# A change to a kernel

A Trainium2 kernel in raw Bass. Each change is traced through the code before it is run; then its result is given, and at the end why.

## The inputs

From the reference program:

~~~python
kernel_name = 'mk_gnn_ffn_d1_gnn_r8_b5e63f'
~~~

The reference program's inputs, by name, type and shape:

~~~text
x: float32 [6250, 512]
src: int32 [100000]
dst: int32 [100000]
L0_gnn_Wq: float32 [512, 512]
L0_gnn_Wk: float32 [512, 512]
L0_gnn_Wv: float32 [512, 512]
L0_gnn_Wo: float32 [512, 512]
L0_gnn_ln1_g: float32 [512]
L0_gnn_ln1_b: float32 [512]
L0_gnn_ln2_g: float32 [512]
L0_gnn_ln2_b: float32 [512]
L0_gnn_W1: float32 [512, 256]
L0_gnn_b1: float32 [256]
L0_gnn_W2: float32 [256, 512]
L0_gnn_b2: float32 [512]
~~~

## The kernel

This version passes the check below. Parts that the changes do not touch are left out, as marked.

~~~python
from contextlib import ExitStack
import concourse.bass as bass
from concourse import mybir
from concourse.alu_op_type import AluOpType as ALU
F32, F32R, BF16, I32 = mybir.dt.float32, mybir.dt.float32r, mybir.dt.bfloat16, mybir.dt.int32
ACT = mybir.ActivationFunctionType
X_AXIS = mybir.AxisListType.X
P = 128
NODES, DM, HEADS, DFF, EDGES = 6250, 512, 8, 256, 100000
DK = DM // HEADS
KC = DM // P
FC = DFF // P
# ... lines 13 to 18 left out
CHUNKS = P // HEADS
# ... lines 20 to 31 left out
MARK, OP_SHL, OP_SHR, ALU_LO, AX_CARRY_LO, OUTPUT_LO, LANES = 0, 16 + 23, 16 + 24, 64, 96, 128, 16
READ_COLS = ((MARK, 1), (OP_SHL, 2), (ALU_LO, AX_CARRY_LO + LANES - ALU_LO))
U_COLS = sum(width for _, width in READ_COLS)
def past(eng, sem, value):
    if isinstance(value, int) and value <= 0:
        return
    eng.wait_ge(sem, value)
# ... lines 39 to 72 left out
def constants(nc, c):
    with ExitStack() as ctx:
# ... lines 75 to 79 left out
        def _(pool):
            pool.iota(c["iota_i"][:, :], pattern=[[1, P]], base=0, channel_multiplier=0).then_inc(lanes_written, 1)
            pool.memset(c["ident"][:, :], 0.0).then_inc(zeros_set, 1)
# ... lines 83 to 85 left out
            pool.affine_select(out=c["ident"][:, :], in_=c["ident"][:, :], compare_op=ALU.not_equal, fill=1.0,
                               base=0, pattern=[[-1, P]], channel_multiplier=1).then_inc(diag_set, 1)
        @block.vector
        def _(dve):
# ... lines 90 to 92 left out
            dve.tensor_copy(c["ident_b"][:, :], c["ident"][:, :]).then_inc(lanes_cast, 1)
def phase0_walk(nc, c, edge_table, last_dst, flags_dram, weights):
    with ExitStack() as ctx:
# ... lines 96 to 113 left out
        at = 3 * KC * DM
# ... lines 115 to 124 left out
        w = c["q"][:, 0:3 * KC * DM].rearrange("p (j n) -> p j n", j=3)
# ... lines 126 to 130 left out
        ps_t = pl.ps("ps_t", [P, 4, P])
# ... lines 132 to 137 left out
        def _(sp):
            sp.dma_start(last_i[:, :], last_dst).then_inc(last_in, 16)
            for j in range(3):
                sp.dma_start(w[:, j, :].rearrange("p (c n) -> p c n", c=KC),
# ... lines 142 to 148 left out
        def _(pool):
# ... lines 150 to 154 left out
            for b in range(STEP_BLOCKS):
                pool.indirect_dma_start(out=edges_i[:, b, :], out_offset=None, in_=edge_table,
                                        in_offset=bass.IndirectOffsetOnAxis(ap=edge_tile_i[:, b:b + 1], axis=0)
                                        ).then_inc(block_in[b], 16)
        @block.vector
        def _(dve):
# ... lines 161 to 172 left out
            dve.tensor_reduce(ended[:, :], below[:, :], axis=X_AXIS, op=ALU.add).then_inc(counted, 1)
            dve.wait_ge(counted, 2)
            dve.tensor_tensor(last_step[:, :], ended[:, :], tile_no[:, :], ALU.add).then_inc(counted, 1)
# ... lines 176 to 178 left out
            dve.tensor_tensor(edge_tile_f[:, :], step_col[:, :], ps_col[:, 0:STEP_BLOCKS], ALU.subtract).then_inc(counted, 1)
            dve.tensor_scalar(first_node[:, :], ps_col[:, 0:STEP_BLOCKS], float(P), None, ALU.mult).then_inc(counted, 1)
# ... lines 181 to 183 left out
            for b in range(STEP_BLOCKS):
# ... lines 185 to 189 left out
                dve.tensor_scalar(local[:, :], edges[:, 1, :], first_node[:, b:b + 1], None, ALU.subtract).then_inc(made, 1)
                dve.tensor_tensor(differs[:, :, :], edges[:, 2:4, :], edges[:, 1:2, :].to_broadcast([P, 2, EDGE_TILE]),
# ... lines 192 to 195 left out
                dve.scalar_tensor_tensor(valid[:, :], local[:, :], float(P - 1), not_low[:, :], ALU.is_le,
                                         ALU.mult).then_inc(made, 1)
                dve.wait_ge(made, m + 5)
                dve.scalar_tensor_tensor(flags[:, b, 0, :], differs[:, 0, :], -BIG, valid[:, :], ALU.mult,
                                         ALU.mult).then_inc(kept, 1)
                dve.tensor_scalar(flags[:, b, 2, :], valid[:, :], -1.0, BIG, ALU.add, ALU.mult).then_inc(made, 1)
                dve.scalar_tensor_tensor(flags[:, b, 1, :], differs[:, 1, :], -BIG, valid[:, :], ALU.mult,
                                         ALU.mult).then_inc(kept, 1)
                dve.wait_ge(turned, b + 1)
                steps = slice(b * P, (b + 1) * P)
                dve.tensor_scalar(c["minus_local"][:, steps, :].rearrange("p s j -> p j s"), ps_t[:, 0:2, :], -1.0, None,
                                  ALU.mult).then_inc(kept, 1)
                dve.wait_ge(kept, 4 * b + 3)
                dve.tensor_copy(c["source"][:, steps, :].rearrange("p s j -> p j s"), ps_t[:, 2:4, :]).then_inc(kept, 1)
                dve.wait_ge(kept, 4 * b + 4)
                dve.tensor_copy(not_low[:, 0:1], valid[:, 0:1]).then_inc(made, 1)
            for j in range(3):
                dve.wait_ge(w_high, j + 1)
                high, low = weights[j][1]
                dve.tensor_tensor(low[:, :], w[:, j, :], high[:, :].bitcast(F32), ALU.subtract).then_inc(w_low, 1)
        @block.scalar
        def _(act):
            for j in range(3):
                act.wait_ge(w_in[j], 16)
                act.activation(weights[j][1][0][:, :], w[:, j, :], ACT.Copy).then_inc(w_high, 1)
        @block.tensor
        def _(pe):
# ... lines 223 to 231 left out
            for b in range(STEP_BLOCKS):
                past(pe, kept, 4 * b)
                pe.wait_ge(made, 7 * b + 2)
                for j in range(HALVES):
                    pe.transpose(ps_t[:, j, :], local[:, j * P:(j + 1) * P], c["ident"][:, :])
                for j in range(HALVES):
                    last = pe.transpose(ps_t[:, 2 + j, :], edges[:, 0, j * P:(j + 1) * P], c["ident"][:, :])
                last.then_inc(turned, 1)
def split_product(pe, out, high_a, low_a, high_b, low_b, pieces, first=0, last=None):
    last = pieces if last is None else last
    for k in range(first, last):
        pe.matmul(out, high_a(k), low_b(k), start=k == 0, stop=False)
        pe.matmul(out, low_a(k), high_b(k), start=False, stop=False)
        end = pe.matmul(out, high_a(k), high_b(k), start=False, stop=k == pieces - 1)
    return end
def phase1_project(nc, c, x, wq, wk, k_dram, hT_dram):
    with ExitStack() as ctx:
        pl = Place(nc, ctx)
        xt = c["edge_heads"][:, 0:4 * DM].rearrange("p (k n) -> p k n", n=DM)
# ... lines 251 to 257 left out
        ps_t = pl.ps("ps_hT", [P, 2, DM])
        ps_q = pl.ps("ps_q", [P, 2, DM])
        ps_k = pl.ps("ps_k", [P, 2, DM])
        x_in = pl.sems("x_in", 4)
        stats_ready, moments_ready, root_ready, rstd_ready, shift_ready = [
            pl.sem(n) for n in ("stats_r", "moments_r", "root_r", "rstd_r", "shift_r")]
        h_ready, h_turned, high_ready, low_ready = pl.sem("h_ready"), pl.sem("h_turned"), pl.sem("high_ready"), pl.sem("low_ready")
# ... lines 265 to 268 left out
        def _(sp):
            def turn(t):
                for i, k, r in t(0):
                    past(sp, h_ready, i - 3)
                    sp.dma_start(xt[:, k, :], x[bass.ds(i * P, P), :]).then_inc(x_in[k], 16)
                for i, k, r in t(3):
                    sp.wait_ge(low_ready, i + 1)
                    for part, tile in enumerate((hT_high, hT_low)):
                        sp.dma_start(hT_dram[bass.ds(i * P, P), part, :], tile[:, k % 2, :].bitcast(F32)).then_inc(h_out[k % 2], 16)
# ... lines 278 to 281 left out
        def _(dve):
            def turn(t):
                for i, k, r in t(0):
                    dve.wait_ge(x_in[k], (r + 1) * 16)
                    past(dve, moments_ready, i)
                    dve.bn_stats(stats[:, :], xt[:, k, :]).then_inc(stats_ready, 1)
# ... lines 288 to 291 left out
                for i, k, r in t(2):
# ... lines 293 to 295 left out
                    dve.tensor_tensor(hT_low[:, k % 2, :], ps_t[:, k % 2, :], hT_high[:, k % 2, :].bitcast(F32),
                                      ALU.subtract).then_inc(low_ready, 1)
                for i, k, r in t(0):
                    dve.wait_ge(root_ready, i + 1)
                    dve.reciprocal(c["ln0"][:, bass.ds(2 * i, 1)], root[:, :]).then_inc(rstd_ready, 1)
                    dve.wait_ge(rstd_ready, i + 1)
                    dve.scalar_tensor_tensor(c["ln0"][:, bass.ds(2 * i + 1, 1)], moments[:, 0:1], -1.0,
                                             c["ln0"][:, bass.ds(2 * i, 1)], ALU.mult, ALU.mult).then_inc(shift_ready, 1)
# ... lines 304 to 309 left out
        def _(act):
            def turn(t):
                for i, k, r in t(0):
                    act.wait_ge(moments_ready, i + 1)
                    past(act, rstd_ready, i)
                    act.activation(root[:, :], moments[:, 1:2], ACT.Sqrt, bias=c["eps"][:, :]).then_inc(root_ready, 1)
                for i, k, r in t(2):
# ... lines 317 to 319 left out
                    act.activation(hT_high[:, k % 2, :], ps_t[:, k % 2, :], ACT.Copy).then_inc(high_ready, 1)
                for i, k, r in t(0):
                    act.wait_ge(shift_ready, i + 1)
                    past(act, h_turned, i - 1)
                    act.activation(h[:, k % 2, :], xt[:, k, :], ACT.Identity, bias=c["ln0"][:, bass.ds(2 * i + 1, 1)],
                                   scale=c["ln0"][:, bass.ds(2 * i, 1)]).then_inc(h_ready, 1)
                for i, k, r in t(3):
                    act.wait_ge(q_done, i + 1)
                    act.activation(c["q"][:, bass.ds(i * DM, DM)], ps_q[:, k % 2, :], ACT.Copy).then_inc(q_kept, 1)
            turns(act, NODE_TILES, 4, 3, turn)
        @block.tensor
        def _(pe):
            def turn(t):
                for i, k, r in t(0):
                    pe.wait_ge(h_ready, i + 1)
                    past(pe, low_ready, i - 1)
                    for n in range(KC):
                        last = pe.transpose(ps_t[:, k % 2, n * P:(n + 1) * P], h[:, k % 2, n * P:(n + 1) * P], c["ident"][:, :])
                    last.then_inc(h_turned, 1)
                for i, k, r in t(1):
                    pe.wait_ge(low_ready, i + 1)
                    for ps, (high, low), done, kept in ((ps_q, wq, q_done, q_kept), (ps_k, wk, k_done, k_kept)):
                        past(pe, kept, i - 1)
                        split_product(pe, ps[:, k % 2, :],
                                      lambda n: hT_high[:, k % 2, n * P:(n + 1) * P], lambda n: hT_low[:, k % 2, n * P:(n + 1) * P],
                                      lambda n: high[:, n * DM:(n + 1) * DM], lambda n: low[:, n * DM:(n + 1) * DM],
                                      KC).then_inc(done, 1)
            turns(pe, NODE_TILES, 4, 1, turn)
        @block.gpsimd
        def _(pool):
            def turn(t):
                for i, k, r in t(0):
                    pool.wait_ge(k_kept, i + 1)
                    apart(pool)
                    pool.dma_start(k_dram[bass.ds(i * P, P), :], kt[:, k % 2, :]).then_inc(k_out[k % 2], 16)
# ... lines 355 to 361 left out
def make_onehots(act, c, far, onehot, far_ready, onehot_ready, free, turn, lag):
    def distance():
        for s, k, r in turn(lag):
            past(act, onehot_ready, s)
            for j in range(HALVES):
                last = act.activation(far[:, j, :], c["iota"][:, :], ACT.Abs,
                                      bias=c["minus_local"][:, bass.ds(s, 1), j:j + 1].rearrange("p s j -> p (s j)"))
            last.then_inc(far_ready, 1)
    def mark():
        for s, k, r in turn(lag):
            act.wait_ge(far_ready, s + 1)
            past(act, free, s - ONEHOTS + 1)
            act.activation(onehot[:, k % ONEHOTS, :, :], far[:, :, :], ACT.Relu, bias=1.0, scale=-1.0).then_inc(onehot_ready, 1)
    return distance, mark
def copy_index(act, c, ring, index_ready, gathered, turn):
    for s, k, r in turn(0):
        past(act, gathered[k % GATHERS], (use_of(k, r, RING, GATHERS) - RING // GATHERS + 1) * 32)
        act.activation(ring[:, k, :], c["source"][:, bass.ds(s, 1), :].rearrange("p s j -> p (s j)"),
                       ACT.Copy).then_inc(index_ready, 1)
def gather_rows(pool, table, rows, ring, index_ready, used, gathered):
    def turn(t):
        for s, k, r in t(0):
# ... lines 384 to 386 left out
            for j in range(HALVES):
                pool.indirect_dma_start(out=rows[:, k % GATHERS, j * DM:(j + 1) * DM], out_offset=None, in_=table,
                                        in_offset=bass.IndirectOffsetOnAxis(ap=ring[:, k, j:j + 1], axis=0)
                                        ).then_inc(gathered[k % GATHERS], 16)
    turns(pool, STEPS, RING, 0, turn)
def phase2_scores(nc, c, wv, k_dram, hT_dram, v_dram):
    with ExitStack() as ctx:
# ... lines 394 to 410 left out
        scores = c["edge_heads"].rearrange("p (h s j) -> p j h s", h=HEADS, j=HALVES)
# ... lines 412 to 415 left out
        def _(sp):
            def turn(t):
                for i, k, r in t(0):
                    past(sp, v_done, i)
                    for part in range(2):
                        sp.dma_start(hT[:, part, :].bitcast(F32), hT_dram[bass.ds(i * P, P), part, :]).then_inc(h_in, 16)
                for i, k, r in t(1):
                    sp.wait_ge(v_kept, i + 1)
                    sp.dma_start(v_dram[bass.ds(i * P, P), :], vt[:, :]).then_inc(v_out, 16)
# ... lines 425 to 427 left out
        def _(act):
            def turn(t):
                distance, mark = make_onehots(act, c, far, onehot, far_ready, onehot_ready, onehot_turned, t, 2)
                distance()
                for s, k, r in t(3):
                    act.wait_ge(onehot_turned, s + 1)
                    past(act, q_spread, s - 1)
                    act.activation(onehotT[:, k % 2, :, :], ps_oh[:, k % 2, 0:HALVES * P].rearrange("p (j e) -> p j e", j=HALVES),
                                   ACT.Copy).then_inc(onehotT_ready, 1)
                mark()
                copy_index(act, c, ring, index_ready, gathered, t)
                if t.k == V_KEPT_AT and t.early and not (isinstance(t.round, int) and t.round == 0):
                    act.wait_ge(v_done, t.round)
                    past(act, v_out, (t.round - 1) * 16)
                    act.activation(vt[:, :], ps_v[:, :], ACT.Copy).then_inc(v_kept, 1)
                for s, k, r in t(5):
                    act.wait_ge(prod_ready, s + 1)
                    for j in range(HALVES):
                        products = prod[:, k % PRODS, (j + 1) * DM - DK:(j + 1) * DM]
                        last = act.activation(products, products, ACT.Copy,
                                              accum_out=scores[:, j, HEADS - 1, bass.ds(s, 1)])
# ... lines 449 to 454 left out
        def _(dve):
            dve.memset(scores[:, :, :, STEPS:], 0.0).then_inc(pad_set, 1)
            def turn(t):
                for s, k, r in t(0):
# ... lines 459 to 462 left out
                    dve.tensor_tensor(prod[:, k % PRODS, :], rows[:, k % GATHERS, :], ps_q[:, k % 2, :],
                                      ALU.mult).then_inc(prod_ready, 1)
                for s, k, r in t(1):
                    dve.wait_ge(prod_ready, s + 1)
                    dve.tensor_reduce(scores[:, :, 0:HEADS - 1, bass.ds(s, 1)].rearrange("p j h s -> p j (h s)"),
                                      prod[:, k % PRODS, :].rearrange("p (j h d) -> p j h d", d=DK, j=HALVES)[:, :, 0:HEADS - 1, :],
                                      axis=X_AXIS, op=ALU.add).then_inc(scored, 1)
            turns(dve, STEPS, RING, 1, turn)
        @block.tensor
        def _(pe):
            tiles = []
            def turn(t):
# ... lines 475 to 482 left out
                for s, k, r in t(1):
# ... lines 484 to 486 left out
                    for j in range(HALVES):
                        last = pe.matmul(ps_q[:, k % 2, j * DM:(j + 1) * DM], onehotT[:, k % 2, j, :],
                                         c["q"][:, bass.ds(tile * DM, DM)], start=True, stop=True)
                    last.then_inc(q_spread, 1)
                if t.early and V_AT <= t.k < V_AT + KC:
# ... lines 492 to 495 left out
                    end = split_product(pe, ps_v[:, :], lambda m: hT[:, 0, m * P:(m + 1) * P], lambda m: hT[:, 1, m * P:(m + 1) * P],
                                        lambda m: wv[0][:, m * DM:(m + 1) * DM], lambda m: wv[1][:, m * DM:(m + 1) * DM],
                                        KC, n, n + 1)
                    if n == KC - 1:
                        end.then_inc(v_done, 1)
            turns(pe, STEPS, RING, 1, turn, split=NODE_TILES)
V_AT, V_KEPT_AT = 3, 3
def node_tiles_of_round(nc, eng, c, r, lag):
    _, tiles = nc.values_load_multi_w_load_instructions(
        c["node_tile"][0:1, bass.ds(r * RING + LEAD - lag, RING)], engines=[eng.engine], min_val=0, max_val=NODE_TILES - 1,
        skip_runtime_bounds_check_because="a count of up to NODE_TILES - 1 comparisons")
    return tiles
def phase3_softmax(nc, c, flags_dram):
    with ExitStack() as ctx:
        pl = Place(nc, ctx)
        seq = pl.sb("seq", [P, SEQ])
        nodes = c["q"]
        fwd, top = nodes[:, 0:SEQ], nodes[:, SEQ:2 * SEQ]
        third = nodes[:, 2 * SEQ:3 * SEQ].bitcast(BF16)
# ... lines 515 to 521 left out
        ps_t = pl.ps("ps_seq", [P, 2, 4, P])
# ... lines 523 to 539 left out
        def _(sp):
            for f, dst, sem in ((2, sink[:, :], sink_in), (0, starts, starts_in), (1, ends, ends_in)):
                for h in range(HEADS):
# ... lines 543 to 545 left out
        def _(dve):
# ... lines 547 to 550 left out
            dve.wait_ge(sink_in, 16 * HEADS)
            for g in range(groups):
                dve.wait_ge(turned, g + 1)
                cols = slice(g * 4 * P, (g + 1) * 4 * P)
                dve.tensor_tensor(seq[:, cols], ps_t[:, g % 2, :, :].rearrange("p a b -> p (a b)"), sink[:, cols],
                                  ALU.add).then_inc(sunk, 1)
            dve.wait_ge(sunk, groups)
            def scan(n, out, reset, data, through, reverse):
                step = -1 if reverse else 1
                o, k, a = out[:, ::step], reset[:, ::step], data[:, ::step]
                linked(dve.tensor_tensor_scan(o, k, a, -BIG, ALU.add, ALU.max))
# ... lines 562 to 568 left out
                shift = 0 if reverse else 2
                linked(dve.tensor_copy(rows[:, :, shift:shift + P], ps_last[:, :, :]))
# ... lines 571 to 577 left out
                linked(dve.tensor_tensor_scan(carry_row[:, ::step], rows[:, 1, r], rows[:, 0, r], -BIG, ALU.add, ALU.max))
# ... lines 579 to 581 left out
                linked(dve.tensor_tensor_scan(o, k, a, carry[:, :], ALU.add, ALU.max))
            dve.wait_ge(starts_in, 16 * HEADS)
            dve.wait_ge(crossings, 2)
            scan(0, fwd, starts, seq[:, :], crossed[:, 0:1], False)
            dve.wait_ge(ends_in, 16 * HEADS)
            scan(1, top, ends, fwd, crossed[:, 1:2], True)
            at["top"] = done[0]
            for cols in part:
                dve.tensor_tensor(seq[:, cols], seq[:, cols], top[:, cols], ALU.subtract).then_inc(less_max, 1)
        @block.scalar
        def _(act):
            act.wait_ge(starts_in, 16 * HEADS)
            act.activation(top, starts, ACT.Copy, accum_out=crossed[:, 0:1]).then_inc(crossings, 1)
            act.wait_ge(ends_in, 16 * HEADS)
            act.wait_ge(crossings, 1)
            act.activation(top, ends, ACT.Copy, accum_out=crossed[:, 1:2]).then_inc(crossings, 1)
            for n, cols in enumerate(part):
                act.wait_ge(less_max, n + 1)
                act.activation(seq[:, cols], seq[:, cols], ACT.Exp, scale=DK ** -0.5).then_inc(expd, 1)
            for g in range(groups):
                act.wait_ge(back_turned, g + 1)
                act.activation(columns[:, :, 4 * g:4 * g + 4],
                               ps_back[:, g % 2, :, :].rearrange("p q m -> p m q"), ACT.Copy).then_inc(back_kept, 1)
        @block.gpsimd
        def _(pool):
            pool.memset(nodes[:, 3 * SEQ:], 0.0).then_inc(cleared, 1)
            pool.wait_ge(scan_done, at["top"])
            pool.memset(fwd, 0.0).then_inc(cleared, 1)
            pool.memset(nodes[:, 2 * SEQ:3 * SEQ], 0.0).then_inc(cleared, 1)
# ... lines 611 to 613 left out
        def _(pe):
            for g in range(groups):
                past(pe, sunk, g - 1)
                for q in range(4):
                    end = pe.transpose(ps_t[:, g % 2, q, :], columns[:, :, 4 * g + q], c["ident"][:, :])
                end.then_inc(turned, 1)
            for n in range(2):
                pe.wait_ge(scan_done, at[n])
                for a in range(2):
                    end = pe.transpose(ps_last[:, a, :], last[:, a:a + 1], c["ident"][:, :])
                end.then_inc(last_turned, 1)
                pe.wait_ge(scan_done, at["row", n])
                pe.matmul(ps_carry[:, :], carry_row[:, :], c["ones"][0:1, 0:1], start=True, stop=True).then_inc(carry_turned, 1)
            for g in range(groups):
                pe.wait_ge(expd, (g + 1) * 4 * P * PARTS // SEQ + ((g + 1) * 4 * P * PARTS % SEQ > 0))
                past(pe, back_kept, g - 1)
                for q in range(4):
                    col = (4 * g + q) * P
                    end = pe.transpose(ps_back[:, g % 2, q, :], seq[:, col:col + P], c["ident"][:, :])
                end.then_inc(back_turned, 1)
def phase4_aggregate(nc, c, v_dram):
    with ExitStack() as ctx:
# ... lines 636 to 643 left out
        ps_z = pl.ps("ps_z", [P, SUMS, DM])[:, :, 0:HEADS]
# ... lines 645 to 649 left out
        nodes = c["q"]
        weights = c["edge_heads"].rearrange("p (h s j) -> p j h s", h=HEADS, j=HALVES)
# ... lines 652 to 663 left out
        def _(dve):
# ... lines 665 to 667 left out
            def turn(t):
                if t.k == 0:
                    tiles.append(node_tiles_of_round(nc, dve, c, t.round, LEAD))
                for s, k, r in t(0):
                    dve.wait_ge(gathered[k % GATHERS], (use_of(k, r, RING, GATHERS) + 1) * 32)
                    past(dve, summed, s - 3)
                    dve.tensor_tensor(prod[:, k % 4, :].rearrange("p (j h d) -> p j h d", d=DK, j=HALVES),
                                      rows[:, k % GATHERS, :].rearrange("p (j h d) -> p j h d", d=DK, j=HALVES),
                                      weights[:, :, :, bass.ds(s, 1)].to_broadcast([P, HALVES, HEADS, DK]),
                                      ALU.mult).then_inc(prod_ready, 1)
                for s, k, r in t(LEAD):
# ... lines 679 to 681 left out
                    dve.tensor_tensor(nodes[:, bass.ds(tile * DM, DM)], nodes[:, bass.ds(tile * DM, DM)],
                                      ps_a[:, k % SUMS, :], ALU.add).then_inc(added, 1)
                    past(dve, z_added, s)
                    dve.tensor_tensor(c["z"][:, bass.ds(tile * HEADS, HEADS)], c["z"][:, bass.ds(tile * HEADS, HEADS)],
                                      ps_z[:, k % SUMS, :], ALU.add).then_inc(z_added, 1)
            turns(dve, STEPS, RING, LEAD, turn)
        @block.tensor
        def _(pe):
            def turn(t):
                for s, k, r in t(0):
# ... lines 692 to 695 left out
                    for j in range(HALVES):
                        pe.matmul(ps_z[:, k % SUMS, :], onehot[:, k % ONEHOTS, j, :],
                                  weights[:, j, :, bass.ds(s, 1)].rearrange("p h s -> p (h s)"), start=j == 0, stop=j == HALVES - 1)
# ... lines 699 to 703 left out
def phase5_mlp(nc, c, x, wo, w1, w2, b1, rows_dram):
    with ExitStack() as ctx:
        pl = Place(nc, ctx)
        weights = {n: (pl.sb(n + "_high", [P, k, m], F32R), pl.sb(n + "_low", [P, k, m], F32R))
                   for n, k, m in (("wo", KC, DM), ("w1", KC, DFF), ("w2", FC, DM))}
        b1_s = pl.sb("b1_s", [P, FC])
        bc = pl.sb("row_constants", [P, 5, DM])
        xt = pl.sb("xt5", [P, 4, DM])
        a_now = pl.sb("a_now", [P, DM])
        aT_high, aT_low = pl.sb("aT_high", [P, 2, DM], F32R), pl.sb("aT_low", [P, 2, DM], F32R)
        h, y, n1, g1, x1 = [pl.sb(n, [P, DM]) for n in ("h5", "y", "n1", "g1", "x1")]
        x1b = pl.sb("x1b", [P, 2, DM])
        x1T_high, x1T_low = pl.sb("x1T_high", [P, DM], F32R), pl.sb("x1T_low", [P, DM], F32R)
        f1T = pl.sb("f1T", [P, FC * P])
        f1T_high, f1T_low = pl.sb("f1T_high", [P, FC * P], F32R), pl.sb("f1T_low", [P, FC * P], F32R)
        r2, n2, g2, xb, xp, u = [pl.sb(n, [P, DM]) for n in ("r2", "n2", "g2", "xb", "xp", "u")]
        st = [pl.sb(f"st{i}", [P, STATS]) for i in range(3)]
        mo = [pl.sb(f"mo{i}", [P, MOMENTS]) for i in range(3)]
        root = [pl.sb(f"root{i}", [P, 1]) for i in range(3)]
        rs = [pl.sb(f"rs{i}", [P, 2]) for i in range(3)]
        ps_t = pl.ps("ps_aT", [P, DM])
        ps_o = pl.ps("ps_o", [P, 2, DM])
        ps_t1 = pl.ps("ps_x1T", [P, DM])
        ps_f1 = pl.ps("ps_f1", [P, FC * P])
        ps_f2 = pl.ps("ps_f2", [P, DM])
        names = ("a_divided a_turned aT_high_ready aT_low_ready o_done h_ready y_ready n1_ready g1_ready x1_ready x1b_ready "
                 "x1_turned x1T_high_ready x1T_low_ready f1_done f1T_ready f1T_high_ready f1T_low_ready f2_done r_ready "
                 "n2_ready g2_ready xb_ready xp_ready u_ready out_ready u_kept w_staged w_high_ready w_low_ready rows_in z_raised z_inverted").split()
        S = {n: pl.sem(n) for n in names}
        x_in = pl.sems("x_in5", 4)
        w_in = pl.sems("w_in5", 3)
        ln = [{k: pl.sem(f"ln{i}_{k}") for k in ("stats", "moments", "root", "rstd", "shift")} for i in range(3)]
        block = ctx.enter_context(nc.Block())
        nodes, u_cols = c["q"], c["u_cols"]
        @block.sync
        def _(sp):
            stage = xt[:, :, :].rearrange("p a n -> p (a n)")
            sp.dma_start(stage.rearrange("p (c n) -> p c n", c=KC), wo.rearrange("(c p) n -> p c n", p=P)).then_inc(w_in[0], 16)
            for j, row in enumerate(rows_dram):
                sp.dma_start(bc[:, j, :], row.rearrange("(a n) -> a n", a=1).to_broadcast([P, DM])).then_inc(S["rows_in"], 16)
            sp.dma_start(b1_s[:, :], b1).then_inc(S["rows_in"], 16)
            sp.wait_ge(S["w_low_ready"], 1)
            sp.dma_start(stage[:, 0:KC * DFF].rearrange("p (c n) -> p c n", c=KC), w1.rearrange("(c p) n -> p c n", p=P)).then_inc(w_in[1], 16)
            sp.dma_start(stage[:, KC * DFF:].rearrange("p (c n) -> p c n", c=FC), w2.rearrange("(c p) n -> p c n", p=P)).then_inc(w_in[2], 16)
            sp.wait_ge(S["w_low_ready"], 3)
            def turn(t):
                for i, k, r in t(0):
                    past(sp, S["xb_ready"], i - 3)
                    past(sp, S["h_ready"], i - 3)
                    sp.dma_start(xt[:, k, :], x[bass.ds(i * P, P), :]).then_inc(x_in[k], 16)
            turns(sp, NODE_TILES, 4, 0, turn)
        def staged_weights():
            stage = xt[:, :, :].rearrange("p a n -> p (a n)")
            for n, (name, cols) in enumerate((("wo", stage), ("w1", stage[:, 0:KC * DFF]), ("w2", stage[:, KC * DFF:]))):
                high, low = (w[:, :, :].rearrange("p a n -> p (a n)") for w in weights[name])
                yield n, cols, high, low
        @block.vector
        def _(dve):
            for n, cols, high, low in staged_weights():
                dve.wait_ge(S["w_high_ready"], n + 1)
                dve.tensor_tensor(low, cols, high.bitcast(F32), ALU.subtract).then_inc(S["w_low_ready"], 1)
            def statistics(j, i, src):
                past(dve, ln[j]["shift"], i)
                dve.bn_stats(st[j][:, :], src).then_inc(ln[j]["stats"], 1)
            def scale_and_shift(j, i, used):
                dve.wait_ge(ln[j]["root"], i + 1)
                past(dve, used, i)
                dve.reciprocal(rs[j][:, 0:1], root[j][:, :]).then_inc(ln[j]["rstd"], 1)
                dve.wait_ge(ln[j]["rstd"], i + 1)
                dve.scalar_tensor_tensor(rs[j][:, 1:2], mo[j][:, 0:1], -1.0, rs[j][:, 0:1], ALU.mult, ALU.mult).then_inc(ln[j]["shift"], 1)
            def aggregate(j, i):
                dve.wait_ge(ln[j]["stats"], i + 1)
# ... lines 776 to 826 stand in the diff
            dve.wait_ge(S["rows_in"], 16 * 6)
            turns(dve, NODE_TILES, 4, 4, turn)
        @block.scalar
        def _(act):
            for n, cols, high, low in staged_weights():
                act.wait_ge(w_in[n], 16)
                act.activation(high, cols, ACT.Copy).then_inc(S["w_high_ready"], 1)
            def take_root(j, i):
                act.wait_ge(ln[j]["moments"], i + 1)
# ... lines 836 to 899 stand in the diff
                    past(pool, S["out_ready"], i)
                    past(pool, S["u_ready"], i)
                    pool.tensor_tensor(xp[:, :], g2[:, :], xb[:, :], ALU.add).then_inc(S["xp_ready"], 1)
                for i, k, r in t(3):
# ... lines 904 to 915 stand in the diff
            pool.wait_ge(S["z_inverted"], 1)
            pool.wait_ge(S["rows_in"], 16 * 6)
            turns(pool, NODE_TILES, 4, 4, turn)
# ... lines 919 to 925 stand in the diff
                        end = split_product(pe, ps_f1[:, f * P:(f + 1) * P],
                                            lambda n: weights["w1"][0][:, n, f * P:(f + 1) * P], lambda n: weights["w1"][1][:, n, f * P:(f + 1) * P],
# ... lines 928 to 951 stand in the diff
                                  lambda n: f1T_high[:, n * P:(n + 1) * P], lambda n: f1T_low[:, n * P:(n + 1) * P],
                                  lambda n: weights["w2"][0][:, n, :], lambda n: weights["w2"][1][:, n, :], FC).then_inc(S["f2_done"], 1)
            pe.wait_ge(S["w_low_ready"], 3)
            turns(pe, NODE_TILES, 4, 4, turn)
def phase6_shift(nc, c, out):
    with ExitStack() as ctx:
        pl = Place(nc, ctx)
        T = NODE_TILES
        G = 3
        hot = pl.sb("hot", [P, T, G, LANES])
        back = pl.sb("back", [P, LANES])
        first = pl.sb("first", [P, T, G])
        found = pl.sb("found", [P, T, G])
        lane = pl.sb("lane", [P, T, G])
        value = pl.sb("value", [P, T])
        value_i = pl.sb("value_i", [P, T], I32)
        by_i = pl.sb("by_i", [P, T], I32)
        left_i = pl.sb("left_i", [P, 2, T], I32)
        shifted = pl.sb("shifted", [P, 2, T])
        op = pl.sb("op", [P, 3, T])
        act_l = pl.sb("act_l", [P, T])
        not_l = pl.sb("not_l", [P, T])
        act_r = pl.sb("act_r", [P, T])
        active = pl.sb("active", [P, T])
        res = pl.sb("res", [P, 2, T])
        sum_i = pl.sb("sum_i", [P, T], I32)
        nib_i = pl.sb("nib_i", [P, 2, T], I32)
        nib = pl.sb("nib", [P, 2, T])
        add = pl.sb("add", [P, T, 2, LANES])
        vec, stored = pl.sem("vector_done6"), pl.sem("stored")
        block = ctx.enter_context(nc.Block())
        u = c["u_cols"].rearrange("p (t u) -> p t u", u=U_COLS)
        nodes = c["q"].rearrange("p (t d) -> p t d", d=DM)
        done = [0]
        @block.vector
        def _(dve):
            def linked(instruction):
                instruction.then_inc(vec, 1)
                done[0] += 1
                dve.wait_ge(vec, done[0])
            lanes = u[:, :, 3:3 + G * LANES].rearrange("p t (g l) -> p t g l", l=LANES)
            linked(dve.tensor_scalar(back[:, :], c["iota"][:, 0:LANES], -float(LANES), None, ALU.add))
            linked(dve.tensor_scalar(hot[:, :, :, :], lanes, 0.5, None, ALU.is_gt))
            flat = hot[:, :, :, :].rearrange("p t g l -> p (t g) l")
            linked(dve.tensor_tensor(flat, flat, back[:, :].unsqueeze(1).to_broadcast([P, T * G, LANES]), ALU.mult))
            linked(dve.tensor_reduce(first[:, :, :].rearrange("p t g -> p (t g)"), flat, axis=X_AXIS, op=ALU.min))
            linked(dve.tensor_scalar(found[:, :, :], first[:, :, :], 0.0, None, ALU.is_lt))
            linked(dve.scalar_tensor_tensor(lane[:, :, :], first[:, :, :], float(LANES), found[:, :, :], ALU.add, ALU.mult))
            linked(dve.scalar_tensor_tensor(value[:, :], lane[:, :, 1], float(LANES), lane[:, :, 0], ALU.mult, ALU.add))
            linked(dve.tensor_copy(value_i[:, :], value[:, :]))
            linked(dve.tensor_copy(by_i[:, :], lane[:, :, 2]))
            linked(dve.tensor_tensor(left_i[:, 0, :], value_i[:, :], by_i[:, :], ALU.logical_shift_left))
            linked(dve.tensor_tensor(left_i[:, 1, :], value_i[:, :], by_i[:, :], ALU.logical_shift_right))
            linked(dve.tensor_scalar(left_i[:, :, :], left_i[:, :, :], 255, None, ALU.bitwise_and))
            linked(dve.tensor_copy(shifted[:, :, :], left_i[:, :, :]))
            for n in range(3):
                linked(dve.tensor_scalar(op[:, n, :], u[:, :, n], 0.5, None, ALU.is_gt))
            linked(dve.tensor_tensor(act_l[:, :], op[:, 0, :], op[:, 1, :], ALU.mult))
            linked(dve.tensor_scalar(not_l[:, :], op[:, 1, :], -1.0, 1.0, ALU.mult, ALU.add))
            linked(dve.tensor_tensor(not_l[:, :], not_l[:, :], op[:, 2, :], ALU.mult))
            linked(dve.tensor_tensor(act_r[:, :], not_l[:, :], op[:, 0, :], ALU.mult))
            linked(dve.tensor_tensor(active[:, :], act_l[:, :], act_r[:, :], ALU.add))
            linked(dve.tensor_scalar(active[:, :], active[:, :], 2.0, None, ALU.mult))
            linked(dve.tensor_tensor(res[:, 0, :], act_l[:, :], shifted[:, 0, :], ALU.mult))
            linked(dve.tensor_tensor(res[:, 1, :], act_r[:, :], shifted[:, 1, :], ALU.mult))
            linked(dve.tensor_tensor(sum_i[:, :], res[:, 0, :], res[:, 1, :], ALU.add))
            linked(dve.tensor_scalar(nib_i[:, 0, :], sum_i[:, :], LANES - 1, None, ALU.bitwise_and))
            linked(dve.tensor_scalar(nib_i[:, 1, :], sum_i[:, :], 4, None, ALU.logical_shift_right))
            linked(dve.tensor_copy(nib[:, :, :], nib_i[:, :, :]))
            for n in range(2):
                linked(dve.tensor_tensor(add[:, :, n, :], c["iota"][:, 0:LANES].unsqueeze(1).to_broadcast([P, T, LANES]),
                                         nib[:, n, :].unsqueeze(2).to_broadcast([P, T, LANES]), ALU.is_equal))
            rows = add[:, :, :, :].rearrange("p t n l -> p t (n l)")
            linked(dve.tensor_tensor(rows, rows, active[:, :].unsqueeze(2).to_broadcast([P, T, 2 * LANES]), ALU.mult))
            target = nodes[:, :, OUTPUT_LO:OUTPUT_LO + 2 * LANES]
            linked(dve.tensor_tensor(target, target, rows, ALU.add))
        @block.sync
        def _(sp):
            sp.wait_ge(vec, done[0])
            sp.dma_start(out.rearrange("(t p) d -> p t d", p=P), nodes).then_inc(stored, 16)
            sp.wait_ge(stored, 16)
def gnn_kernel(nc, x, edge_table, last_dst, Wq, Wk, Wv, Wo, ln1_g, ln1_b, ln2_g, ln2_b, W1, b1, W2, b2, out):
# ... lines 1034 to 1037 left out
    with ExitStack() as ctx:
        pl = Place(nc, ctx)
        c = {
            "iota_i": pl.sb("iota_i", [P, P], I32), "iota": pl.sb("iota", [P, P]),
            "ident": pl.sb("ident", [P, P]), "ident_b": pl.sb("ident_b", [P, P], BF16), "ones": pl.sb("ones", [P, P]),
            "eps": pl.sb("eps", [P, 1]),
            "ln0": pl.sb("ln0", [P, 2 * NODE_TILES]),
            "z": pl.sb("z", [P, HEADS * NODE_TILES]),
# ... lines 1046 to 1048 left out
        with ExitStack() as edges:
# ... lines 1050 to 1053 left out
            c["edge_heads"] = edge.sb("edge_heads", [P, SCAN_STEPS * HALVES * HEADS])[:, :]
            with ExitStack() as projected:
                v_weights = Place(nc, projected)
                wv = (v_weights.sb("wv_high", [P, KC * DM], F32R), v_weights.sb("wv_low", [P, KC * DM], F32R))
                with ExitStack() as first:
                    qk_weights = Place(nc, first)
                    wq, wk = [(qk_weights.sb(n + "_high", [P, KC * DM], F32R), qk_weights.sb(n + "_low", [P, KC * DM], F32R))
# ... lines 1061 to 1066 left out
        with nc.sbuf_tensor("u_cols", [P, NODE_TILES * U_COLS], F32) as u_cols:
# ... lines 1068 to 1095 left out
~~~

## The check

Each version is built for the chip and then run in the instruction-level simulator with its race detector on. The run must end, and the outputs must be finite and agree with the reference within bounds. A version can fail by a data race, a semaphore race, a deadlock, NaN or inf, wrong values, a read of memory that it has not written, or a refusal by the build. The simulator fills memory that was never written with NaN and refuses most reads of bytes that still belong to an earlier tile.

## Change 1, to the kernel above

~~~diff
--- before.py
+++ after.py
@@ -776,51 +776,52 @@
                 apart(dve)
                 dve.bn_aggr(mo[j][:, :], st[j][:, :]).then_inc(ln[j]["moments"], 1)
             def turn(t):
-                for i, k, r in t(4):
-                    dve.wait_ge(S["r_ready"], i + 1)
-                    statistics(1, i, r2[:, :])
-                for i, k, r in t(2):
-                    dve.wait_ge(S["n1_ready"], i + 1)
-                    past(dve, S["x1_ready"], i)
-                    dve.tensor_tensor(g1[:, :], n1[:, :], bc[:, 0, :], ALU.mult).then_inc(S["g1_ready"], 1)
-                for i, k, r in t(4):
-                    aggregate(1, i)
-                    scale_and_shift(1, i, S["n2_ready"])
-                    dve.wait_ge(S["n2_ready"], i + 1)
-                    past(dve, S["xp_ready"], i)
-                    dve.tensor_tensor(g2[:, :], n2[:, :], bc[:, 2, :], ALU.mult).then_inc(S["g2_ready"], 1)
-                for i, k, r in t(3):
-                    dve.wait_ge(S["f1T_high_ready"], i + 1)
-                    past(dve, S["f2_done"], i)
-                    dve.tensor_tensor(f1T_low[:, :], f1T[:, :], f1T_high[:, :].bitcast(F32), ALU.subtract).then_inc(S["f1T_low_ready"], 1)
-                for i, k, r in t(0):
-                    dve.wait_ge(S["aT_high_ready"], i + 1)
-                    past(dve, S["o_done"], i - 1)
-                    dve.tensor_tensor(aT_low[:, k % 2, :], ps_t[:, :], aT_high[:, k % 2, :].bitcast(F32), ALU.subtract).then_inc(S["aT_low_ready"], 1)
-                for i, k, r in t(4):
-                    dve.wait_ge(S["xp_ready"], i + 1)
-                    statistics(2, i, xp[:, :])
-                    aggregate(2, i)
-                    scale_and_shift(2, i, S["u_ready"])
-                for i, k, r in t(1):
-                    dve.wait_ge(S["o_done"], i + 1)
-                    dve.wait_ge(S["h_ready"], i + 1)
-                    past(dve, S["n1_ready"], i)
-                    dve.tensor_tensor(y[:, :], h[:, :], ps_o[:, k % 2, :], ALU.add).then_inc(S["y_ready"], 1)
-                    dve.wait_ge(S["y_ready"], i + 1)
-                    statistics(0, i, y[:, :])
-                    aggregate(0, i)
                 for i, k, r in t(2):
                     dve.wait_ge(S["x1T_high_ready"], i + 1)
                     past(dve, S["f1_done"], i)
                     dve.tensor_tensor(x1T_low[:, :], ps_t1[:, :], x1T_high[:, :].bitcast(F32), ALU.subtract).then_inc(S["x1T_low_ready"], 1)
                 for i, k, r in t(1):
-                    scale_and_shift(0, i, S["n1_ready"])
+                    aggregate(0, i)
                 for i, k, r in t(3):
                     dve.wait_ge(S["f2_done"], i + 1)
                     dve.wait_ge(S["x1b_ready"], i + 1)
                     past(dve, S["n2_ready"], i)
                     dve.tensor_tensor(r2[:, :], x1b[:, k % 2, :], ps_f2[:, :], ALU.add).then_inc(S["r_ready"], 1)
+                for i, k, r in t(1):
+                    scale_and_shift(0, i, S["n1_ready"])
+                for i, k, r in t(3):
+                    statistics(1, i, r2[:, :])
+                for i, k, r in t(0):
+                    dve.wait_ge(S["aT_high_ready"], i + 1)
+                    past(dve, S["o_done"], i - 1)
+                    dve.tensor_tensor(aT_low[:, k % 2, :], ps_t[:, :], aT_high[:, k % 2, :].bitcast(F32), ALU.subtract).then_inc(S["aT_low_ready"], 1)
+                for i, k, r in t(3):
+                    aggregate(1, i)
+                for i, k, r in t(1):
+                    dve.wait_ge(S["n1_ready"], i + 1)
+                    past(dve, S["x1_ready"], i)
+                    dve.tensor_tensor(g1[:, :], n1[:, :], bc[:, 0, :], ALU.mult).then_inc(S["g1_ready"], 1)
+                for i, k, r in t(4):
+                    statistics(2, i, xp[:, :])
+                    aggregate(2, i)
+                for i, k, r in t(3):
+                    scale_and_shift(1, i, S["n2_ready"])
+                for i, k, r in t(4):
+                    scale_and_shift(2, i, S["u_ready"])
+                for i, k, r in t(2):
+                    dve.wait_ge(S["f1T_high_ready"], i + 1)
+                    past(dve, S["f2_done"], i)
+                    dve.tensor_tensor(f1T_low[:, :], f1T[:, :], f1T_high[:, :].bitcast(F32), ALU.subtract).then_inc(S["f1T_low_ready"], 1)
+                for i, k, r in t(3):
+                    dve.wait_ge(S["n2_ready"], i + 1)
+                    past(dve, S["xp_ready"], i)
+                    dve.tensor_tensor(g2[:, :], n2[:, :], bc[:, 2, :], ALU.mult).then_inc(S["g2_ready"], 1)
+                for i, k, r in t(0):
+                    dve.wait_ge(S["o_done"], i + 1)
+                    dve.wait_ge(S["h_ready"], i + 1)
+                    past(dve, S["n1_ready"], i)
+                    dve.tensor_tensor(y[:, :], h[:, :], ps_o[:, k % 2, :], ALU.add).then_inc(S["y_ready"], 1)
+                    statistics(0, i, y[:, :])
             dve.tensor_scalar(c["z"][:, :], c["z"][:, :], 1e-30, None, ALU.max).then_inc(S["z_raised"], 1)
             dve.wait_ge(S["z_raised"], 1)
             dve.reciprocal(c["z"][:, :], c["z"][:, :]).then_inc(S["z_inverted"], 1)
@@ -836,64 +837,65 @@
                 past(act, ln[j]["rstd"], i)
                 act.activation(root[j][:, :], mo[j][:, 1:2], ACT.Sqrt, bias=c["eps"][:, :]).then_inc(ln[j]["root"], 1)
             def turn(t):
-                for i, k, r in t(4):
-                    take_root(1, i)
-                    act.wait_ge(ln[1]["shift"], i + 1)
-                    past(act, S["g2_ready"], i)
-                    act.activation(n2[:, :], r2[:, :], ACT.Identity, bias=rs[1][:, 1:2], scale=rs[1][:, 0:1]).then_inc(S["n2_ready"], 1)
-                for i, k, r in t(3):
+                for i, k, r in t(1):
+                    take_root(0, i)
+                for i, k, r in t(0):
+                    act.wait_ge(S["a_turned"], i + 1)
+                    past(act, S["o_done"], i - 1)
+                    act.activation(aT_high[:, k % 2, :], ps_t[:, :], ACT.Copy).then_inc(S["aT_high_ready"], 1)
+                for i, k, r in t(1):
+                    act.wait_ge(ln[0]["shift"], i + 1)
+                    past(act, S["g1_ready"], i)
+                    act.activation(n1[:, :], y[:, :], ACT.Identity, bias=rs[0][:, 1:2], scale=rs[0][:, 0:1]).then_inc(S["n1_ready"], 1)
+                for i, k, r in t(0):
+                    act.wait_ge(x_in[k], (r + 1) * 16)
+                    past(act, S["y_ready"], i)
+                    act.activation(h[:, :], xt[:, k, :], ACT.Identity, bias=c["ln0"][:, bass.ds(2 * i + 1, 1)],
+                                   scale=c["ln0"][:, bass.ds(2 * i, 1)]).then_inc(S["h_ready"], 1)
+                for i, k, r in t(2):
                     act.wait_ge(S["f1_done"], i + 1)
                     past(act, S["f1T_low_ready"], i)
                     for f in range(FC):
                         last = act.activation(f1T[:, f * P:(f + 1) * P], ps_f1[:, f * P:(f + 1) * P], ACT.Relu, bias=b1_s[:, f:f + 1])
                     last.then_inc(S["f1T_ready"], 1)
+                for i, k, r in t(3):
+                    take_root(1, i)
+                for i, k, r in t(2):
                     act.wait_ge(S["f1T_ready"], i + 1)
                     past(act, S["f2_done"], i)
                     act.activation(f1T_high[:, :], f1T[:, :], ACT.Copy).then_inc(S["f1T_high_ready"], 1)
-                for i, k, r in t(0):
-                    act.wait_ge(S["a_turned"], i + 1)
-                    past(act, S["o_done"], i - 1)
-                    act.activation(aT_high[:, k % 2, :], ps_t[:, :], ACT.Copy).then_inc(S["aT_high_ready"], 1)
-                for i, k, r in t(1):
-                    act.wait_ge(x_in[k], (r + 1) * 16)
-                    past(act, S["y_ready"], i)
-                    act.activation(h[:, :], xt[:, k, :], ACT.Identity, bias=c["ln0"][:, bass.ds(2 * i + 1, 1)],
-                                   scale=c["ln0"][:, bass.ds(2 * i, 1)]).then_inc(S["h_ready"], 1)
                 for i, k, r in t(4):
                     take_root(2, i)
+                for i, k, r in t(3):
+                    act.wait_ge(ln[1]["shift"], i + 1)
+                    past(act, S["g2_ready"], i)
+                    act.activation(n2[:, :], r2[:, :], ACT.Identity, bias=rs[1][:, 1:2], scale=rs[1][:, 0:1]).then_inc(S["n2_ready"], 1)
+                for i, k, r in t(4):
                     act.wait_ge(ln[2]["shift"], i + 1)
                     past(act, S["out_ready"], i)
                     past(act, S["u_kept"], i)
                     act.activation(u[:, :], xp[:, :], ACT.Identity, bias=rs[2][:, 1:2], scale=rs[2][:, 0:1]).then_inc(S["u_ready"], 1)
-                for i, k, r in t(2):
+                for i, k, r in t(1):
                     act.wait_ge(S["x1_turned"], i + 1)
                     past(act, S["f1_done"], i)
                     act.activation(x1T_high[:, :], ps_t1[:, :], ACT.Copy).then_inc(S["x1T_high_ready"], 1)
-                for i, k, r in t(1):
-                    take_root(0, i)
                 for i, k, r in t(4):
                     act.wait_ge(S["u_ready"], i + 1)
                     for n, (first, width) in enumerate(READ_COLS):
                         at = sum(w for _, w in READ_COLS[:n])
                         last = act.activation(u_cols[:, bass.ds(i * U_COLS + at, width)], u[:, first:first + width], ACT.Copy)
                     last.then_inc(S["u_kept"], 1)
-                for i, k, r in t(1):
-                    act.wait_ge(ln[0]["shift"], i + 1)
-                    past(act, S["g1_ready"], i)
-                    act.activation(n1[:, :], y[:, :], ACT.Identity, bias=rs[0][:, 1:2], scale=rs[0][:, 0:1]).then_inc(S["n1_ready"], 1)
             act.wait_ge(S["rows_in"], 16 * 6)
             turns(act, NODE_TILES, 4, 4, turn)
         @block.gpsimd
         def _(pool):
             def turn(t):
-                for i, k, r in t(2):
-                    pool.wait_ge(S["g1_ready"], i + 1)
-                    past(pool, S["x1_turned"], i)
-                    past(pool, S["x1b_ready"], i)
-                    pool.tensor_tensor(x1[:, :], g1[:, :], bc[:, 1, :], ALU.add).then_inc(S["x1_ready"], 1)
-                    pool.wait_ge(S["x1_ready"], i + 1)
-                    past(pool, S["r_ready"], i - 1)
-                    pool.tensor_tensor(x1b[:, k % 2, :], x1[:, :], bc[:, 4, :], ALU.add).then_inc(S["x1b_ready"], 1)
+                for i, k, r in t(0):
+                    past(pool, S["a_turned"], i)
+                    pool.tensor_tensor(a_now[:, :].rearrange("p (h d) -> p h d", d=DK),
+                                       nodes[:, bass.ds(i * DM, DM)].rearrange("p (h d) -> p h d", d=DK),
+                                       c["z"][:, bass.ds(i * HEADS, HEADS)].unsqueeze(2).to_broadcast([P, HEADS, DK]),
+                                       ALU.mult).then_inc(S["a_divided"], 1)
                 for i, k, r in t(4):
                     pool.wait_ge(S["g2_ready"], i + 1)
                     pool.wait_ge(S["xb_ready"], i + 1)
@@ -904,12 +906,14 @@
                     pool.wait_ge(x_in[k], (r + 1) * 16)
                     past(pool, S["xp_ready"], i)
                     pool.tensor_tensor(xb[:, :], xt[:, k, :], bc[:, 3, :], ALU.add).then_inc(S["xb_ready"], 1)
-                for i, k, r in t(0):
-                    past(pool, S["a_turned"], i)
-                    pool.tensor_tensor(a_now[:, :].rearrange("p (h d) -> p h d", d=DK),
-                                       nodes[:, bass.ds(i * DM, DM)].rearrange("p (h d) -> p h d", d=DK),
-                                       c["z"][:, bass.ds(i * HEADS, HEADS)].unsqueeze(2).to_broadcast([P, HEADS, DK]),
-                                       ALU.mult).then_inc(S["a_divided"], 1)
+                for i, k, r in t(1):
+                    pool.wait_ge(S["g1_ready"], i + 1)
+                    past(pool, S["x1_turned"], i)
+                    past(pool, S["x1b_ready"], i)
+                    pool.tensor_tensor(x1[:, :], g1[:, :], bc[:, 1, :], ALU.add).then_inc(S["x1_ready"], 1)
+                    pool.wait_ge(S["x1_ready"], i + 1)
+                    past(pool, S["r_ready"], i - 1)
+                    pool.tensor_tensor(x1b[:, k % 2, :], x1[:, :], bc[:, 4, :], ALU.add).then_inc(S["x1b_ready"], 1)
                 for i, k, r in t(4):
                     pool.wait_ge(S["u_ready"], i + 1)
                     pool.tensor_tensor(nodes[:, bass.ds(i * DM, DM)], xp[:, :], u[:, :], ALU.add).then_inc(S["out_ready"], 1)
@@ -919,7 +923,13 @@
         @block.tensor
         def _(pe):
             def turn(t):
-                for i, k, r in t(3):
+                for i, k, r in t(0):
+                    pe.wait_ge(S["a_divided"], i + 1)
+                    past(pe, S["aT_low_ready"], i)
+                    for n in range(KC):
+                        end = pe.transpose(ps_t[:, n * P:(n + 1) * P], a_now[:, n * P:(n + 1) * P], c["ident"][:, :])
+                    end.then_inc(S["a_turned"], 1)
+                for i, k, r in t(2):
                     pe.wait_ge(S["x1T_low_ready"], i + 1)
                     past(pe, S["f1T_ready"], i)
                     for f in range(FC):
@@ -928,24 +938,18 @@
                                             lambda n: x1T_high[:, n * P:(n + 1) * P], lambda n: x1T_low[:, n * P:(n + 1) * P], KC)
                     end.then_inc(S["f1_done"], 1)
                 for i, k, r in t(0):
-                    pe.wait_ge(S["a_divided"], i + 1)
-                    past(pe, S["aT_low_ready"], i)
-                    for n in range(KC):
-                        end = pe.transpose(ps_t[:, n * P:(n + 1) * P], a_now[:, n * P:(n + 1) * P], c["ident"][:, :])
-                    end.then_inc(S["a_turned"], 1)
-                for i, k, r in t(1):
                     pe.wait_ge(S["aT_low_ready"], i + 1)
                     past(pe, S["y_ready"], i - 1)
                     split_product(pe, ps_o[:, k % 2, :],
                                   lambda n: aT_high[:, k % 2, n * P:(n + 1) * P], lambda n: aT_low[:, k % 2, n * P:(n + 1) * P],
                                   lambda n: weights["wo"][0][:, n, :], lambda n: weights["wo"][1][:, n, :], KC).then_inc(S["o_done"], 1)
-                for i, k, r in t(2):
+                for i, k, r in t(1):
                     pe.wait_ge(S["x1_ready"], i + 1)
                     past(pe, S["x1T_low_ready"], i)
                     for n in range(KC):
                         end = pe.transpose(ps_t1[:, n * P:(n + 1) * P], x1[:, n * P:(n + 1) * P], c["ident"][:, :])
                     end.then_inc(S["x1_turned"], 1)
-                for i, k, r in t(3):
+                for i, k, r in t(2):
                     pe.wait_ge(S["f1T_low_ready"], i + 1)
                     past(pe, S["r_ready"], i)
                     split_product(pe, ps_f2[:, :],
~~~

### Trace

1. Hunks, in order.
 - DVE `turn`: stages reordered and relagged. y moves to lag 0, g1 to 1, f1T_low to 2, and LN1 and g2 to 3. Touches y, st, mo, rs, r2, g1, g2, xp, aT_low, x1T_low, f1T_low. The three waits in front of `statistics` go: `r_ready`, `xp_ready`, `y_ready`.
 - ACT `turn`: root0 and n1 stay at lag 1, h moves to 0, f1T and f1T_high to 2, LN1 root and n2 to 3, x1T_high to 1.
 - Pool `turn`: a_now goes first; x1 and x1b move to lag 1 behind xb; xp and out stay at lag 4.
 - PE `turn`: o to lag 0, x1T to 1, f1 and f2 to 2.
 - No tile, bank or shape changes, so no space question arises.

2. Does the reordering deadlock? Take turn T.
 - DVE starts with x1T_low(T-2), whose x1T_high(T-2) comes from ACT turn T-1. r2(T-3) needs f2(T-3), the end of PE turn T-1, and x1b(T-3) from Pool turn T-2.
 - scale0(T-1) needs root0(T-1), first on ACT, after DVE's `aggregate(0, i)`.
 - aT_low(T) needs aT_high(T), from a_turned(T), from a_divided(T), first on Pool. g1(T-1) needs n1(T-1), which follows shift0.
 - PE f1(T-2) needs x1T_low(T-2), already issued; ACT f1T(T-2) follows. root1(T-3) needs agg1(T-3), which stands behind aT_low. root2(T-4) needs agg2(T-4), behind g1(T-1). n2(T-3) then needs shift1(T-3), which DVE issues before its f1T_low wait.
 - g2(T-3) carries `past(dve, S["xp_ready"], i)`, a count of T-3: xp(T-4), from g2(T-4) of turn T-1. y(T) needs o_done(T) and h(T), both reachable.
 - Pool x1b(T-1) needs r_ready at T-2, that is r2(T-3), early on DVE. PE f2(T-2) needs the same r2(T-3). No edge points back within the turn. At T=0 only lag 0 runs: a_now, transposes, aT_high, aT_low, o, h, y. At the last drain turn the lag 4 stages run alone, with inputs from earlier turns. No cycle appears in the printed lines.

3. Are the PSUM users still apart? ps_t: `past(pe, S["aT_low_ready"], i)` holds the next transpose until DVE has read, and DVE reads after `aT_high_ready`. ps_f1 waits `f1T_ready`, ps_f2 waits `r_ready`, ps_t1 waits `x1T_low_ready`, and ps_o has two slots with `y_ready` at i-1. All are closed by those lines.

4. What now orders `statistics(2, i, xp[:, :])` after Pool's write of xp? The body of `statistics` is `past(dve, ln[j]["shift"], i)` and then `bn_stats`; it waits for a previous DVE result, not for xp. The old `dve.wait_ge(S["xp_ready"], i + 1)` is gone.
 - First trip, T=4, tile 0: Pool writes xp with `.then_inc(S["xp_ready"], 1)`, making it 1. Waits on xp_ready issued so far by DVE: g2(0) in turn 3, `past(..., 0)`, which issues nothing. The g2(1) wait for 1 comes later in turn 4 than the read.
 - Could another wait imply it? In turn 4 DVE has waited on aT_high_ready 5, which implies a_divided(4), and Pool issues a_now(4) before xp(0). n1_ready 4 rests on ACT and DVE. f2_done 2 and x1b_ready 2 rest on Pool turn 2. None follows xp(0).
 - Middle, T=20, tile 16: the read needs xp_ready 17. The last DVE wait on it, g2(16) in turn 19, was for 16. Pool writes xp(16) only after g2_ready 17, from the end of DVE turn 19, so write and read are concurrent.
 - Last tile, T=52: i=48 has the same gap. Nothing orders a Pool write and a DVE read of xp. At tile 0 the read may also meet unwritten xp.

5. Does y have the same gap inside one engine? `dve.tensor_tensor(y[:, :], ...).then_inc(S["y_ready"], 1)` is followed directly by `statistics(0, i, y[:, :])`. At i=0 its `past` issues nothing; at i=1 it waits for shift0 at 1, finished before y(1). So bn_stats reads y with no wait on y_ready, already in turn 0. The Trainium skill's VectorE page says its DRAIN does not make a same-engine read-after-write safe: a following read without a semaphore can see stale data. This is an unordered pair on every schedule.

6. And r2? r2(T-3) is followed by scale_and_shift(0), whose waits end on `ln[j]["rstd"]` of a later DVE instruction, then bn_stats of r2. From turn 4 on another DVE op and waits stand between; at T=3 too, since tile 2 is in lag 1. No wait names r_ready, and whether the later completion counts as proof is undecided; it is weaker than y.

7. Weighing: the deadlock and PSUM suspicions close. The y read in turn 0 is met first and is unordered on every schedule; the xp read in turn 4 is a cross-engine race, certain from the printed lines, and could otherwise show as unwritten data. The forecast is that the race detector stops this version on y or xp.

Verdict before the run: it fails with a data race (chance of passing: 4 in 100).

### Result

The version failed with a data race.

~~~text
RaceCondition: Single-core race (core 0)
READ(y) without proper synchronization with prior op WRITE(y) which is DVE instruction #2602, but this READ is only synchronized with DVE instructions through #2601.
Prior Instruction I-5593 : DVE TensorTensor wait:S[h_ready]>=1 out=[dt.float32@y_set:[[512, 128], [1, 512]]] in=[dt.float32@h5_set:[[512, 128], [1, 512]], dt.float32@ps_o_set:[[1024, 128], [1, 512]]] op=AluOpType.add  update:S[y_ready]++1
Current Instruction I-5594 : DVE BNStats out=[dt.float32@st0_set:[[6, 128], [1, 6]]] in=[dt.float32@y_set:[[512, 128], [1, 512]]]  update:S[ln0_stats]++1
~~~

## Trying a fix

Step 5 found it: y's TensorTensor is DVE #2602, I-5593, while the BNStats I-5594 is synchronized only through #2601, with no wait on y_ready. The repair restores that wait, xp_ready from step 4, and r_ready, which step 6 left undecided.

~~~diff
--- before.py
+++ after.py
@@ -791,4 +791,5 @@
                     scale_and_shift(0, i, S["n1_ready"])
                 for i, k, r in t(3):
+                    dve.wait_ge(S["r_ready"], i + 1)
                     statistics(1, i, r2[:, :])
                 for i, k, r in t(0):
@@ -803,4 +804,5 @@
                     dve.tensor_tensor(g1[:, :], n1[:, :], bc[:, 0, :], ALU.mult).then_inc(S["g1_ready"], 1)
                 for i, k, r in t(4):
+                    dve.wait_ge(S["xp_ready"], i + 1)
                     statistics(2, i, xp[:, :])
                     aggregate(2, i)
@@ -822,4 +824,5 @@
                     past(dve, S["n1_ready"], i)
                     dve.tensor_tensor(y[:, :], h[:, :], ps_o[:, k % 2, :], ALU.add).then_inc(S["y_ready"], 1)
+                    dve.wait_ge(S["y_ready"], i + 1)
                     statistics(0, i, y[:, :])
             dve.tensor_scalar(c["z"][:, :], c["z"][:, :], 1e-30, None, ALU.max).then_inc(S["z_raised"], 1)
~~~

Each bn_stats now waits for the count that its source's write raises. The y and r2 writes precede their waits on DVE. The new cross-engine wait is for xp(T-4), whose g2(T-4) and xb(T-4) come from turn T-1, and Pool issues xp before x1, so no cycle appears. The remaining stage reuses keep their guards. The main risk is a second fault that the early stop hid. Chance of passing: 90 in 100.

The patched version passed the check.

The run confirms that the three waits together clear the detector and bring no deadlock in the simulator; the patched version was not run on a chip. The patch cures the fault and keeps the new stage order and lags. It gives up only letting DVE start a `bn_stats` before the write of its source has completed, by Pool for xp and by DVE itself for y and r2. The waits on `r_ready` and `xp_ready` were not tested alone, so the run does not prove each one's need.

## Why change 1 failed

Before the change, `dve.wait_ge(S["y_ready"], i + 1)` stood between the write of y and `statistics(0, i, y[:, :])`. The `past(dve, ln[j]["shift"], i)` inside `statistics` cannot replace it: it issues nothing at tile 0, and later it concerns the previous tile's shift, which precedes the new y.

The deciding rule comes from the message and from the Trainium skill's VectorE page: the DRAIN does not make a same-engine read-after-write safe. The page's stale reads, measured on trn2 with no semaphore between two consecutive DVE ops, were of a per-partition scalar operand and of the tail of a tile just written. A `bn_stats` over the whole of y is not among those cases, so harm to this pair on a chip is possible but not shown. By the code the xp pair, a Pool write against a DVE read, is a real race too; it was not run alone.

The trace in hindsight. Step 5 decided it: y is written, then read by `bn_stats` with no wait on `y_ready`, already at tile 0.

Step 6 is false in "From turn 4 on another DVE op and waits stand between". With 49 tiles, which 6250 / 128 rounds up to, lag 1 has no tile in turns 50 and 51. `scale_and_shift(0, ...)` then falls away, and `statistics(1, i, r2[:, :])` directly follows the write of r2 for tiles 47 and 48, with only the previous tile's shift awaited. That is y's fault again; it was not run alone. The body of `turns` is among the left-out lines, so this reading takes it that a stage without a tile is skipped in the drain turns, as the trace does.

The gap of step 4, xp, is closed in the patched version by the wait on `xp_ready`. Its pass, with the order of stages unchanged, also settles step 2's deadlock doubt and step 3's PSUM doubt for the simulator.

To carry over. When pipeline stages are split and moved, list each deleted wait and check, at the first trip and in the drain turns where neighbouring stages drop out, that every reader still waits on its writer's completion, directly or through another wait that implies it, including a writer on the same Vector queue.
